# A change to a kernel

A Trainium2 kernel in raw Bass. Each change is traced through the code before it is run; then its result is given, and at the end why.

## The inputs

From the reference program:

~~~python
kernel_name = 'mk_recurrent_d1_jaxref_r8_bcf1b4'
_drawn_inputs = setup_inputs
def setup_inputs(seed: int=0):
    np.random.seed(seed)
    _w = jnp.asarray
    def _L0_attn_setup():
        import jax, jax.numpy as jnp
        import numpy as np
        import math
        B, T, D = (4, 512, 128)
        H, DK, DV, C = (8, 128, 128, 64)
        def _rms_norm(x, eps=1e-06):
            return x * jax.lax.rsqrt(jnp.mean(x * x, axis=-1, keepdims=True) + eps)
        key = jax.random.key(seed)
        ks = jax.random.split(key, 7)
        s = 0.02
        return {'x': jax.random.normal(ks[0], (B, T, D), jnp.float32), 'Wq': jax.random.normal(ks[1], (H * DK, D), jnp.float32) * s, 'Wk': jax.random.normal(ks[2], (H * DK, D), jnp.float32) * s, 'Wv': jax.random.normal(ks[3], (H * DV, D), jnp.float32) * s, 'Wg': jax.random.normal(ks[4], (H, D), jnp.float32) * s, 'bg': jnp.full((H,), 3.0, jnp.float32), 'Wo': jax.random.normal(ks[5], (D, H * DV), jnp.float32) * s, 'qk_gain': jnp.asarray(4.0, jnp.float32)}
    _L0_attn_in = _L0_attn_setup()
    def _L0_ffn_setup():
        import jax, jax.numpy as jnp
        import numpy as np
        DIM = 128
        def _reference_tuple_inner(x, W_r, W_k, W_v, mu_r, mu_k):
            B, T, C = x.shape
            x_prev = jnp.concatenate([jnp.zeros((B, 1, C), x.dtype), x[:, :-1, :]], axis=1)
            xr = mu_r * x + (1.0 - mu_r) * x_prev
            xk = mu_k * x + (1.0 - mu_k) * x_prev
            r = jax.nn.sigmoid(jnp.einsum('btc,dc->btd', xr, W_r))
            k = jnp.einsum('btc,dc->btd', xk, W_k)
            k_act = jnp.square(jax.nn.relu(k))
            out = r * jnp.einsum('btc,dc->btd', k_act, W_v)
            new_state = x[:, -1, :]
            return (out, new_state)
        key = jax.random.key(seed)
        ks = jax.random.split(key, 6)
        B, T, C = (8, 256, DIM)
        x = jax.random.normal(ks[0], (B, T, C), dtype=jnp.float32)
        s = 1.0 / np.sqrt(C)
        W_r = jax.random.uniform(ks[1], (C, C), jnp.float32, -s, s)
        W_k = jax.random.uniform(ks[2], (C, C), jnp.float32, -s, s)
        W_v = jax.random.uniform(ks[3], (C, C), jnp.float32, -s, s)
        mu_r = jax.random.uniform(ks[4], (C,), jnp.float32)
        mu_k = jax.random.uniform(ks[5], (C,), jnp.float32)
        return {'x': x, 'W_r': W_r, 'W_k': W_k, 'W_v': W_v, 'mu_r': mu_r, 'mu_k': mu_k}
    _L0_ffn_in = _L0_ffn_setup()
    _d = {'L0_attn_x': _L0_attn_in['x'], 'L0_attn_Wq': _L0_attn_in['Wq'], 'L0_attn_Wk': _L0_attn_in['Wk'], 'L0_attn_Wv': _L0_attn_in['Wv'], 'L0_attn_Wg': _L0_attn_in['Wg'], 'L0_attn_bg': _L0_attn_in['bg'], 'L0_attn_Wo': _L0_attn_in['Wo'], 'L0_attn_qk_gain': _L0_attn_in['qk_gain'], 'L0_ffn_W_r': _L0_ffn_in['W_r'], 'L0_ffn_W_k': _L0_ffn_in['W_k'], 'L0_ffn_W_v': _L0_ffn_in['W_v'], 'L0_ffn_mu_r': _L0_ffn_in['mu_r'], 'L0_ffn_mu_k': _L0_ffn_in['mu_k']}
    _x0 = _d['L0_attn_x']
    _d['L0_attn_x'] = jax.random.normal(jax.random.fold_in(jax.random.key(seed), 1), (16, 512, 128), dtype=_x0.dtype)
    del _x0
    return _d
def setup_inputs(seed=0):
    import zlib
    import numpy as np
    out = dict(_drawn_inputs(seed))
    spreads = {'L0_attn_bg': (3.0, 0.6)}
    factors = {'L0_attn_Wg': 42.917}
    for name, (base, spread) in spreads.items():
        noise = np.random.default_rng([zlib.crc32(name.encode()), seed]).standard_normal(out[name].shape)
        drawn = base * np.exp(spread * noise) if base else spread * noise
        out[name] = jnp.asarray(drawn.astype(out[name].dtype))
    for name, factor in factors.items():
        out[name] = (out[name] * factor).astype(out[name].dtype)
    return out
~~~

## The kernel

This version passes the check below. Parts that the changes do not touch are left out, as marked.

~~~python
from contextlib import ExitStack
import numpy as np
import concourse.bass as bass
from concourse import mybir
F32 = mybir.dt.float32
F32R = mybir.dt.float32r
BF16 = mybir.dt.bfloat16
ALU = mybir.AluOpType
ACT = mybir.ActivationFunctionType
AX = mybir.AxisListType
P = 128
CH = 64
BANK = 512
# ... lines 14 to 16 left out
def build(nc, x, Wq, Wk, Wv, Wg, bg, Wo, gain, Wr, Wkf, Wvf, mu_r, mu_k, out):
    NSEQ, T, D = x.shape
    H = Wg.shape[0]
    DK = Wq.shape[0] // H
    NT = T // P
    HW = H * D
    HB = BANK // D
# ... lines 24 to 26 left out
    with ExitStack() as ctx:
# ... lines 28 to 33 left out
        def sem(name):
            return ctx.enter_context(nc.semaphore(name))
# ... lines 36 to 47 left out
        mask = sb("mask", [P, CH])
        ident = sb("ident", [P, P])
# ... lines 50 to 58 left out
        xs = pair("xs", [P, NT, D])
# ... lines 60 to 98 left out
        k_rms = pair("k_rms", [P, HW])
        p_q = pair("p_q", [P, H, P])
        p_dec = sb("p_dec", [P, H, P])
        own = pair("own", [P, H, CH])
# ... lines 103 to 105 left out
        att = pair("att", [P, H, P])
# ... lines 107 to 109 left out
        SC = bank("SC", 2)
        BK = [bank("BK0"), bank("BK1")]
        OUT = bank("OUT")
        MI = bank("MI")
        SCh = SC[:, :].rearrange("p (h s) -> p h s", h=H)
# ... lines 115 to 120 stand in the diff
        pick_ready = sem("pick_ready")
        small_ready = sem("small_ready")
        setup_filled = sem("setup_filled")
# ... lines 124 to 129 left out
        xn_ready = sem("xn_ready")
        xT_filled = sem("xT_filled")
        xT_ready = sem("xT_ready")
        xhi_ready = sem("xhi_ready")
        xlo_ready = sem("xlo_ready")
# ... lines 135 to 147 left out
        krelu_ready = sem("krelu_ready")
# ... lines 149 to 152 left out
        ffn_ready = sem("ffn_ready")
# ... lines 154 to 165 left out
        partsT_ready = sem("partsT_ready")
        krms_filled = sem("krms_filled")
        krms_ready = sem("krms_ready")
        qrms_filled = sem("qrms_filled")
        pq_ready = sem("pq_ready")
        vscale_done = sem("vscale_done")
        vscaled_ready = sem("vscaled_ready")
        pdec_ready = sem("pdec_ready")
        scores_filled = sem("scores_filled")
        own_ready = sem("own_ready")
        mask_ready = sem("mask_ready")
# ... lines 177 to 181 left out
        att_a_ready = sem("att_a_ready")
        att_b_ready = sem("att_b_ready")
        attT_filled = sem("attT_filled")
        attT_ready = sem("attT_ready")
# ... lines 186 to 188 left out
        state_ready = sem("state_ready")
        sg_ready = sem("sg_ready")
        outT_filled = sem("outT_filled")
        y_ready = sem("y_ready")
        block = ctx.enter_context(nc.Block())
        def need(eng, s, n):
            if not (isinstance(n, int) and n <= 0):
                eng.wait_ge(s, n)
        def job(s, j, k):
            return 2 * HB + 6 + s * 32 + (0, 6, 12, 22)[j] + k
        def tile_job(s, j, k):
            if j > 0:
                return job(s, j - 1, k)
            if isinstance(s, int) and s == 0:
                return 2 * HB + k
            return job(s - 1, NT - 1, k)
        def p_job(s, h):
            if isinstance(s, int) and s == 0:
                return h
            return job(s - 1, 2 + h // HB, 6 + h % HB)
        def sequences(eng, run):
            run(0, 0, False)
            run(1, 1, False)
            with eng.Fori(1, NSEQ // 2 - 1) as i:
                run(i * 2, 0, False)
                run(i * 2 + 1, 1, False)
            run(NSEQ - 2, 0, False)
            run(NSEQ - 1, 1, True)
        SPLIT_JOBS = (0, 1, 2, 3, 7, 8, 9, 10)
        def split_dst(n, hi):
            cols = {0: 0, 1: BANK, 2: HW, 3: HW + BANK, 9: 2 * HW, 10: 2 * HW + BANK}
            if n in cols:
                t, c = (w_hi if hi else w_lo), cols[n]
            else:
                t, c = (a_hi if hi else a_lo), (n - 7) * BANK
            return t[:, c:c + BANK]
        @block.sync
        def _(sp):
            sp.dma_start(xs[0][:, :, :], x[0].rearrange("(j p) d -> p j d", p=P)).then_inc(x_in[0], 16)
            sp.dma_start(wq_in, Wq.rearrange("(h e) c -> e h c", h=H)).then_inc(weights_in, 16)
            sp.dma_start(wk_in, Wk.rearrange("(h e) c -> e h c", h=H)).then_inc(weights_in, 16)
            sp.dma_start(wv_in[:, :, :], Wv.rearrange("(h e) c -> e h c", h=H)).then_inc(weights_in, 16)
            sp.dma_start(wo_in[:, :], Wo).then_inc(weights_in, 16)
            sp.dma_start(wg_in[:, :], Wg).then_inc(weights_in, 16)
            for n, w in enumerate((Wr, Wkf, Wvf)):
                sp.dma_start(ffn_in[:, n, :], w).then_inc(weights_in, 16)
            sp.dma_start(bg_all[:, :], bg.partition_broadcast(P)).then_inc(weights_in, 16)
            sp.dma_start(gain_all[:, :], gain.partition_broadcast(P)).then_inc(weights_in, 16)
            sp.dma_start(mu[:, 0:1], mu_r.rearrange("(p o) -> p o", o=1)).then_inc(weights_in, 16)
# ... lines 238 to 250 stand in the diff
            sp.wait_ge(y_out, 16 * NSEQ)
        NWEIGHTS = 16 * 12
        @block.tensor
        def _(pe):
# ... lines 255 to 257 left out
            for n in range(11):
                need(pe, setup_read, n - 1)
                pb = PJ[n % 2]
                if n < 4:
                    w = (wq_in, wk_in)[n // 2]
                    for i in range(HB):
                        last = pe.transpose(pb[:, i * D:(i + 1) * D], w[:, (n % 2) * HB + i, :], ident[:, :])
                elif n < 6:
                    for i in range(HB):
                        h = (n - 4) * HB + i
                        last = pe.transpose(pb[:, i * D:(i + 1) * D], wo_in[:, h * D:(h + 1) * D], ident[:, :])
                elif n == 6:
                    for i in range(3):
                        pe.transpose(pb[:, i * D:(i + 1) * D], ffn_in[:, i, :], ident[:, :])
                    last = pe.transpose(pb[:, 3 * D:3 * D + H], wg_in[:, :], ident[0:H, 0:H])
                elif n < 9:
# ... lines 274 to 283 left out
            def xT_stage(s, par):
                pe.wait_ge(xn_ready, s + 1)
                for j in range(NT):
                    last = pe.transpose(MI[:, j * P:(j + 1) * P], xn[par][:, j, :], ident[:, :])
                last.then_inc(xT_filled, 1)
            def z_stage(s, par):
                pe.wait_ge(xhi_ready, s + 1)
                for j in range(NT):
                    last = pe.matmul(MI[:, j * H:(j + 1) * H], xT[par][:, 1 + j * P:1 + (j + 1) * P],
                                     small_wT[:, 3 * D:3 * D + H], start=True, stop=True)
                last.then_inc(z_filled, 1)
# ... lines 295 to 300 left out
            def r_stage(s):
                pe.wait_ge(decay_ready, s + 1)
                pe.wait_ge(xrk_ready, s + 1)
                pe.matmul(MI[:, :], small_wT[:, 0:D], xr[:, :], start=True, stop=True).then_inc(r_filled, 1)
            def k_stage(s):
                pe.wait_ge(rexp_ready, s + 1)
# ... lines 307 to 313 stand in the diff
                need(pe, proj_read, n - 1)
                for i, (lhsT, rhs) in enumerate(hi_lo_pairs):
                    last = pe.matmul(PJ_of(n), lhsT, rhs, start=(i == 0), stop=(i == len(hi_lo_pairs) - 1))
# ... lines 317 to 320 left out
            def p_stage(s, par, hs, first_job):
                pe.wait_ge(xlo_ready, s + 1)
                for i, h in enumerate(hs):
# ... lines 324 to 327 left out
            def project(par, j, first_job, ks):
                t = slice(j * P, (j + 1) * P)
                for k in ks:
                    parity_of[0] = k % 2
                    cols = slice(k * BANK, (k + 1) * BANK)
                    product(first_job + k, [(xT_hi[par][:, t], w_hi[:, cols]), (xT_hi[par][:, t], w_lo[:, cols]),
                                            (xT_lo[par][:, t], w_hi[:, cols])])
            def spread(dst, j0, b):
                for i in range(HB):
# ... lines 337 to 342 stand in the diff
                if j == 0:
                    need(pe, y_ready, s)
                for h in range(H):
                    if h % HB == 0:
                        pe.wait_ge(attT_ready, g * 2 + 1 + h // HB)
                    last = pe.matmul(OUT[:, j * P:(j + 1) * P], vp[j % 2][:, h * D:(h + 1) * D],
                                     attT[j % 2][:, h, :], start=(j == 0 and h == 0), stop=(h == H - 1))
                last.then_inc(av_done, 1)
            def finish(s):
                pe.wait_ge(sg_ready, s + 1)
                for j in range(NT):
                    last = pe.transpose(OUT[:, j * P:(j + 1) * P], sgT[:, j * P:(j + 1) * P], ident[:, :])
# ... lines 355 to 357 left out
            z_stage(0, 0)
            gate_stage(0)
            r_stage(0)
            k_stage(0)
            p_stage(0, 0, range(H), 0)
            project(0, 0, 2 * HB, range(6))
            def run(s, par, last_s):
                for j in range(NT):
# ... lines 366 to 415 stand in the diff
                        for h in range(H):
                            if h % HB == 0:
                                pe.wait_ge(pdec_ready, s * 6 + 2 * (j - 1) + h // HB + 1)
                            last = pe.matmul(OUT[:, j * P:(j + 1) * P], state[:, h, :], p_dec[:, h, :],
                                             start=(h == 0), stop=False)
                        last.then_inc(cross_done, 1)
                    if nxt:
# ... lines 423 to 437 stand in the diff
                        p_stage(s + 1, 1 - par, (0, 1), job(s, j, 6))
                        r_stage(s + 1)
                        p_stage(s + 1, 1 - par, (2,), job(s, j, 8))
                        k_stage(s + 1)
# ... lines 442 to 454 stand in the diff
        def _(act):
            for n in SPLIT_JOBS:
                act.wait_ge(setup_filled, n + 1)
                act.activation(split_dst(n, True), PJ[n % 2][:, :], ACT.Copy).then_inc(setup_hi, 1)
            def norm_stage(s):
                act.wait_ge(var_ready, s + 1)
                act.activation(ln_var[:, :], mean_var[:, :, 1], ACT.Ln, bias=eps[:, 0:1]).then_inc(lnvar_done, 1)
                act.wait_ge(lnvar_done, s + 1)
                act.activation(rstd[:, :], ln_var[:, :], ACT.Exp, scale=-0.5).then_inc(rstd_ready, 1)
            def xT_stage(s, par):
                act.wait_ge(xT_filled, s + 1)
                act.activation(xT[par][:, 1:1 + T], MI[:, :], ACT.Copy).then_inc(xT_ready, 1)
                act.activation(xT_hi[par][:, :], MI[:, :], ACT.Copy).then_inc(xhi_ready, 1)
            def mix_stage(s, par):
                act.wait_ge(xT_ready, s + 1)
                act.wait_ge(small_ready, 2)
                need(act, xrk_ready, s)
                act.activation(mix_r[:, :], xT[par][:, 0:T], ACT.Copy, scale=one_minus_mu[:, 0:1]).then_inc(mix_ready, 1)
                act.activation(mix_k[:, :], xT[par][:, 0:T], ACT.Copy, scale=one_minus_mu[:, 1:2]).then_inc(mix_ready, 1)
            def gate_log_stage(s):
                act.wait_ge(zneg_ready, s + 1)
                act.activation(z_l1p[:, :, :], z_neg[:, :, :], ACT.Exp).then_inc(zexp_done, 1)
                act.wait_ge(zexp_done, s + 1)
                act.activation(z_l1p[:, :, :], z_l1p[:, :, :], ACT.Ln, bias=1.0).then_inc(zl1p_ready, 1)
# ... lines 479 to 484 left out
            def r_stage(s):
                act.wait_ge(r_filled, s + 1)
                need(act, rone_done, s)
                act.activation(r_exp[:, :], MI[:, :], ACT.Exp, scale=-1.0).then_inc(rexp_ready, 1)
            def k_stage(s):
                act.wait_ge(k_filled, s + 1)
                act.activation(k_relu[:, :], MI[:, :], ACT.Relu).then_inc(krelu_ready, 1)
                act.wait_ge(krelu_ready, s + 1)
                need(act, v_filled, s)
                act.activation(k_act[:, :], k_relu[:, :], ACT.Square).then_inc(kact_ready, 1)
            def f_stage(s):
                act.wait_ge(ffn_ready, s + 1)
                act.activation(f_exp[:, :], ffn[:, :], ACT.Exp, scale=-1.0).then_inc(fexp_ready, 1)
            def p_stage(s, par, hs, first_job):
                for i, h in enumerate(hs):
                    act.wait_ge(proj_filled, first_job + i + 1)
                    act.activation(p_raw[par][:, h, :], PJ[h % 2][:, :], ACT.Copy).then_inc(proj_read, 1)
            def squares(b, first_job, k):
                act.wait_ge(proj_filled, first_job + k + 1)
                for i in range(HB):
                    last = act.activation(squared[:, k * HB + i, :], PJ[k % 2][:, i * D:(i + 1) * D], ACT.Square,
                                          accum_out=ssq[b][:, k * HB + i:k * HB + i + 1])
                last.then_inc(proj_read, 1)
            def rms_stage(b, first_job, count):
                act.wait_ge(proj_read, first_job + 4)
                act.activation(ln_ms[:, :], ssq[b][:, :], ACT.Ln, bias=eps[:, 1:2], scale=1.0 / DK)\
                    .then_inc(lnms_done, 1)
                act.wait_ge(lnms_done, count)
                act.activation(rms[b][:, :], ln_ms[:, :], ACT.Exp, scale=-0.5).then_inc(rms_ready, 1)
            def v_stage(b, first_job, tiles_done):
                need(act, av_done, tiles_done)
                for k in (4, 5):
                    act.wait_ge(proj_filled, first_job + k + 1)
                    act.activation(vp[b][:, (k - 4) * BANK:(k - 3) * BANK], PJ[k % 2][:, :], ACT.Copy)\
                        .then_inc(proj_read, 1)
            act.preload_act_table_set("natural_log_exp_and_others")
            act.wait_ge(small_ready, 2)
            norm_stage(0)
            xT_stage(0, 0)
            mix_stage(0, 0)
            gate_log_stage(0)
            decay_stage(0, 0)
            r_stage(0)
            k_stage(0)
            p_stage(0, 0, range(H), 0)
            for k in range(4):
                squares(0, 2 * HB, k)
            rms_stage(0, 2 * HB, 1)
            v_stage(0, 2 * HB, 0)
            def attT_stage(b, g):
                for half in range(2):
                    act.wait_ge(attT_filled, g * 2 + half + 1)
                    act.activation(attT[b][:, half * HB:(half + 1) * HB, :],
                                   SCh[:, half * HB:(half + 1) * HB, :], ACT.Copy).then_inc(attT_ready, 1)
            def run(s, par, last_s):
                for j in range(NT):
# ... lines 541 to 569 stand in the diff
                    if j == 1:
                        f_stage(s)
                    if j == 2 and not last_s:
                        decay_stage(s + 1, 1 - par)
                        p_stage(s + 1, 1 - par, (0, 1), job(s, j, 6))
                        r_stage(s + 1)
                        p_stage(s + 1, 1 - par, (2,), job(s, j, 8))
                        k_stage(s + 1)
                        p_stage(s + 1, 1 - par, (3,), job(s, j, 9))
                    if j == 3 and not last_s:
                        p_stage(s + 1, 1 - par, range(HB, H), job(s, j, 6))
            sequences(act, run)
            attT_stage(1, NSEQ * NT - 1)
        @block.vector
        def _(dve):
# ... lines 585 to 587 left out
            for b in range(2):
                dve.memset(xT[b][:, 0:1], 0.0)
                dve.memset(att[b][:, :, :], 0.0)
# ... lines 591 to 593 left out
            dve.memset(span[0:CH, 0, :], 1.0)
            dve.memset(span[:, 1, :], 1.0)
            dve.memset(span[CH:P, 2, 0:CH], 1.0).then_inc(consts_ready, 1)
            dve.wait_ge(weights_in, NWEIGHTS)
            dve.tensor_scalar(one_minus_mu[:, :], mu[:, :], -1.0, 1.0, ALU.mult, ALU.add).then_inc(small_ready, 1)
            def norm_stats(s, par, loads):
                dve.wait_ge(x_in[par], loads)
                for j in range(NT):
                    last = dve.bn_stats(stats[:, j, :], xs[par][:, j, :])
                last.then_inc(stats_done, 1)
                dve.wait_ge(stats_done, s + 1)
                dve.memset(scratch[:, :], 0.0)
                for j in range(NT):
                    last = dve.bn_aggr(mean_var[:, j, :], stats[:, j, :])
                last.then_inc(var_ready, 1)
            def norm_stage(s, par):
                dve.wait_ge(var_ready, s + 1)
                dve.wait_ge(rstd_ready, s + 1)
                for j in range(NT):
                    last = dve.tensor_scalar(xn[par][:, j, :], xs[par][:, j, :], mean_var[:, j, 0:1],
                                             rstd[:, j:j + 1], ALU.subtract, ALU.mult)
                last.then_inc(xn_ready, 1)
            def xlo_stage(s, par):
                dve.wait_ge(xhi_ready, s + 1)
                dve.tensor_tensor(xT_lo[par][:, :], xT[par][:, 1:1 + T], xT_hi[par][:, :].bitcast(F32),
                                  ALU.subtract).then_inc(xlo_ready, 1)
            def mix_stage(s, par):
                dve.wait_ge(mix_ready, s * 2 + 2)
                need(dve, k_filled, s)
                dve.scalar_tensor_tensor(xr[:, :], xT[par][:, 1:1 + T], mu[:, 0:1], mix_r[:, :], ALU.mult, ALU.add)
                dve.scalar_tensor_tensor(xk[:, :], xT[par][:, 1:1 + T], mu[:, 1:2], mix_k[:, :], ALU.mult, ALU.add)\
                    .then_inc(xrk_ready, 1)
            def z_stage(s):
                dve.wait_ge(z_filled, s + 1)
                dve.tensor_tensor(zb[:, :, :], MI[:, 0:NT * H].rearrange("p (j h) -> p j h", j=NT),
                                  bg_all[:, :].rearrange("p (o h) -> p o h", o=1).broadcast_to([P, NT, H]), ALU.add)\
                    .then_inc(zb_done, 1)
                dve.wait_ge(zb_done, s + 1)
                dve.scalar_tensor_tensor(z_neg[:, :, :], zb[:, :, :], -1.0, zb[:, :, :], ALU.mult, ALU.min)\
                    .then_inc(zneg_ready, 1)
# ... lines 634 to 638 left out
            def r_stage(s, half):
                if half == 0:
                    dve.wait_ge(rexp_ready, s + 1)
                    need(dve, ffn_ready, s)
                    dve.tensor_scalar(r_sig[:, :], r_exp[:, :], 1.0, None, ALU.add).then_inc(rone_done, 1)
                    dve.wait_ge(rone_done, s + 1)
                t = slice(half * HALF, (half + 1) * HALF)
                dve.reciprocal(r_sig[:, t], r_sig[:, t]).then_inc(rsig_done, 1)
            def v_stage(s):
                dve.wait_ge(v_filled, s + 1)
                dve.wait_ge(rsig_done, s * 2 + 2)
                dve.tensor_tensor(ffn[:, :], MI[:, :], r_sig[:, :], ALU.mult).then_inc(ffn_ready, 1)
            def f_stage(s, half):
                if half == 0:
                    dve.wait_ge(fexp_ready, s + 1)
                    dve.tensor_scalar(f_exp[:, :], f_exp[:, :], 1.0, None, ALU.add).then_inc(fone_done, 1)
                    dve.wait_ge(fone_done, s + 1)
                t = slice(half * HALF, (half + 1) * HALF)
                dve.reciprocal(f_exp[:, t], f_exp[:, t]).then_inc(fsig_done, 1)
            def silu_stage(s, par):
                dve.wait_ge(fsig_done, s * 2 + 2)
                dve.tensor_tensor(gT[par][:, :], ffn[:, :], f_exp[:, :], ALU.mult).then_inc(gT_ready, 1)
            def split_factors(b, count):
                dve.wait_ge(rms_ready, count)
                need(dve, partsT_filled, count - 1)
                dve.tensor_scalar(rms[b][:, 0:H], rms[b][:, 0:H], gain_all[:, 0:1], None, ALU.mult).then_inc(gained, 1)
                dve.wait_ge(gained, count)
                dve.tensor_copy(parts[:, 0:NR], rms[b][:, :]).then_inc(split_step, 1)
                dve.wait_ge(split_step, count * 4 - 3)
                dve.tensor_tensor(res1[:, :], rms[b][:, :], parts[:, 0:NR], ALU.subtract).then_inc(split_step, 1)
                dve.wait_ge(split_step, count * 4 - 2)
                dve.tensor_copy(parts[:, NR:2 * NR], res1[:, :]).then_inc(split_step, 1)
                dve.wait_ge(split_step, count * 4 - 1)
# ... lines 672 to 677 stand in the diff
                if n in SPLIT_JOBS:
                    dve.wait_ge(setup_hi, SPLIT_JOBS.index(n) + 1)
                    last = dve.tensor_tensor(split_dst(n, False), PJ[n % 2][:, :], split_dst(n, True).bitcast(F32),
                                             ALU.subtract)
                elif n < 6:
# ... lines 683 to 687 left out
            norm_stage(0, 0)
            xlo_stage(0, 0)
            z_stage(0)
            gate_stage(0)
            mix_stage(0, 0)
            split_factors(0, 1)
            r_stage(0, 0)
            def run(s, par, last_s):
                first = isinstance(s, int) and s == 0
                for j in range(NT):
# ... lines 698 to 700 left out
                    dve.tensor_copy(partsT[b][:, :], MI16[:, 0:P]).then_inc(partsT_ready, 1)
                    if j == 0 and not first:
                        dve.wait_ge(av_done, g)
                        dve.wait_ge(gT_ready, s)
                        dve.tensor_tensor(sgT[:, :], OUT[:, :], gT[1 - par][:, :], ALU.mult).then_inc(sg_ready, 1)
                    if j == 0:
                        dve.wait_ge(proj_read, p_job(s, H - 1) + 1)
                    for half in range(2):
# ... lines 709 to 739 stand in the diff
                    dve.tensor_reduce(total[:, :], own[b][:, :, :], AX.X, ALU.add).then_inc(total_done, 1)
                    dve.wait_ge(total_done, g + 1)
                    dve.reciprocal(inv_total[b][:, :], total[:, :]).then_inc(inv_ready, 1)
# ... lines 743 to 753 stand in the diff
                        for half in range(2):
                            dve.wait_ge(incr_filled, s * 6 + 2 * j + half + 1)
                            if j == 0:
                                last = dve.tensor_copy(
                                    state[:, half * HB:(half + 1) * HB, :].rearrange("p h d -> p (h d)"),
                                    BK[half][:, :])
                            else:
                                if half == 0:
                                    dve.wait_ge(state_ready, s * 6 + 2 * j)
                                for i in range(HB):
                                    h = half * HB + i
                                    last = dve.scalar_tensor_tensor(
# ... lines 766 to 783 stand in the diff
                return v[:, :].rearrange("p (h o) -> p h o", o=1).broadcast_to([P, H, CH])
            sequences(dve, run)
            dve.wait_ge(av_done, NSEQ * NT)
# ... lines 787 to 795 stand in the diff
            pool.memset(ident16[:, :], 0.0)
            pool.memset(mask[:, :], 0.0)
            pool.memset(pick[:, :, :], 0.0).then_inc(pick_ready, 1)
            pool.wait_ge(pick_ready, 1)
            for m in (ident, ident16):
                pool.affine_select(out=m[:, :], in_=m[:, :], compare_op=ALU.not_equal, fill=1.0, base=0,
                                   pattern=[[-1, P]], channel_multiplier=1).then_inc(pick_ready, 1)
            for a in range(2):
                pool.wait_ge(pick_ready, 3 + a)
                rows = mask[a * CH:(a + 1) * CH, :]
                pool.affine_select(out=rows, in_=rows, compare_op=ALU.is_ge, fill=MASKED, base=0,
                                   pattern=[[-1, CH]], channel_multiplier=1).then_inc(pick_ready, 1)
# ... lines 808 to 812 left out
            def run(s, par, last_s):
                for j in range(NT):
# ... lines 815 to 818 left out
                    need(pool, att_b_ready, g)
                    if j < NT - 1:
                        pool.wait_ge(rms_ready, g + 1)
                        need(pool, incr_filled, s * 6 + 2 * j)
                        pool.tensor_tensor(v_scale[:, :], rms[b][:, H:NR], decay[par][:, 1, j, :], ALU.mult)\
# ... lines 824 to 826 left out
                        for half in range(2):
                            hs = slice(half * HB, (half + 1) * HB)
                            cs = slice(half * BANK, (half + 1) * BANK)
                            pool.tensor_tensor(
                                v_scaled[:, cs].rearrange("p (h d) -> p h d", h=HB),
                                vp[b][:, cs].rearrange("p (h d) -> p h d", h=HB),
                                v_scale[:, hs].rearrange("p (h o) -> p h o", o=1).broadcast_to([P, HB, D]),
                                ALU.mult).then_inc(vscaled_ready, 1)
                    if j > 0:
                        need(pool, cross_done, s * 3 + j - 1)
                        for half in range(2):
                            pool.wait_ge(pq_ready, g * 2 + half + 1)
                            hs = slice(half * HB, (half + 1) * HB)
                            pool.tensor_tensor(
                                p_dec[:, hs, :].rearrange("p h (a t) -> p (h a) t", a=2),
# ... lines 842 to 851 stand in the diff
                                       .broadcast_to([CH, H, CH]), ALU.mult).then_inc(att_b_ready, 1)
            sequences(pool, run)
_INS = ["x", "Wq", "Wk", "Wv", "Wg", "bg", "Wo", "gain", "Wr", "Wkf", "Wvf", "mu_r", "mu_k"]
# ... lines 855 to 871 left out
~~~

## The check

Each version is built for the chip and then run in the instruction-level simulator with its race detector on. The run must end, and the outputs must be finite and agree with the reference within bounds. A version can fail by a data race, a semaphore race, a deadlock, NaN or inf, wrong values, a read of memory that it has not written, or a refusal by the build. The simulator fills memory that was never written with NaN and refuses most reads of bytes that still belong to an earlier tile.

## Change 1, to the kernel above

~~~diff
--- before.py
+++ after.py
@@ -115,6 +115,7 @@
         MI16 = MI[:, :].bitcast(BF16)
         weights_in = sem("weights_in")
         x_in = [sem("x_in0"), sem("x_in1")]
+        residual_in = sem("residual_in")
         y_out = sem("y_out")
         zeroed = sem("zeroed")
         consts_ready = sem("consts_ready")
@@ -238,13 +239,16 @@
             sp.dma_start(mu[:, 1:2], mu_k.rearrange("(p o) -> p o", o=1)).then_inc(weights_in, 16)
             sp.dma_start(xs[1][:, :, :], x[1].rearrange("(j p) d -> p j d", p=P)).then_inc(x_in[1], 16)
             def run(s, par, last):
-                if isinstance(s, int) and s == 0:
-                    return
-                sp.wait_ge(y_ready, s)
-                if not last:
-                    sp.dma_start(xs[1 - par][:, :, :],
-                                 x[s + 1].rearrange("(j p) d -> p j d", p=P)).then_inc(x_in[1 - par], 16)
-                sp.dma_start(out[s - 1].rearrange("(j p) d -> p j d", p=P), y[:, :, :]).then_inc(y_out, 16)
+                known = isinstance(s, int)
+                if not (known and s + 2 >= NSEQ):
+                    sp.wait_ge(xn_ready, s + 1)
+                    sp.dma_start(xs[par][:, :, :], x[s + 2].rearrange("(j p) d -> p j d", p=P))\
+                        .then_inc(x_in[par], 16)
+                if not (known and s == 0):
+                    sp.wait_ge(y_ready, s)
+                    sp.dma_start(out[s - 1].rearrange("(j p) d -> p j d", p=P), y[:, :, :]).then_inc(y_out, 16)
+                    sp.wait_ge(y_out, s * 16)
+                sp.dma_start(y[:, :, :], x[s].rearrange("(j p) d -> p j d", p=P)).then_inc(residual_in, 16)
             sequences(sp, run)
             sp.wait_ge(y_ready, NSEQ)
             sp.dma_start(out[NSEQ - 1].rearrange("(j p) d -> p j d", p=P), y[:, :, :]).then_inc(y_out, 16)
@@ -307,7 +311,7 @@
                 pe.matmul(MI[:, :], small_wT[:, D:2 * D], xk[:, :], start=True, stop=True).then_inc(k_filled, 1)
             def v_stage(s):
                 pe.wait_ge(kact_ready, s + 1)
-                pe.wait_ge(partsT_ready, s * NT + 2)
+                pe.wait_ge(partsT_ready, s * NT + 1)
                 pe.matmul(MI[:, :], small_wT[:, 2 * D:3 * D], k_act[:, :], start=True, stop=True)\
                     .then_inc(v_filled, 1)
             def product(n, hi_lo_pairs):
@@ -337,6 +341,13 @@
                     last = pe.matmul(dst[:, i * P:(i + 1) * P], pick[:, j0 + i, :], partsT[b % 2][:, :],
                                      start=True, stop=True)
                 return last
+            def turn(b, g):
+                pe.wait_ge(att_a_ready, g + 1)
+                pe.wait_ge(att_b_ready, g + 1)
+                for half in range(2):
+                    for h in range(half * HB, (half + 1) * HB):
+                        last = pe.transpose(SC[:, h * P:(h + 1) * P], att[b][:, h, :], ident[:, :])
+                    last.then_inc(attT_filled, 1)
             def attend(s, par, j):
                 g = s * NT + j
                 pe.wait_ge(proj_read, tile_job(s, j, 5) + 1)
@@ -366,50 +377,49 @@
                     g = s * NT + j
                     nxt = not (last_s and j == NT - 1)
                     np_, nj = (par, j + 1) if j < NT - 1 else (1 - par, 0)
+                    if nxt:
+                        if j == NT - 1:
+                            pe.wait_ge(xlo_ready, s + 2)
+                        project(np_, nj, job(s, j, 0), (0,))
                     pe.wait_ge(parts_ready, g + 1)
-                    if j == 2 and not last_s:
+                    if j == 0:
+                        pe.wait_ge(krelu_ready, s + 1)
+                        need(pe, partsT_ready, g)
+                    elif j == 1:
+                        pe.wait_ge(ffn_ready, s + 1)
+                    elif j == 2 and not last_s:
                         pe.wait_ge(xhi_ready, s + 2)
                     elif j == 3 and not last_s:
                         pe.wait_ge(krelu_ready, s + 2)
-                    elif j == 2:
-                        pe.wait_ge(ffn_ready, s + 1)
-                    elif j == 0 and isinstance(s, int) and s == 0:
-                        pe.wait_ge(krelu_ready, 1)
                     else:
                         pe.wait_ge(partsT_ready, g)
                     pe.transpose(MI16[:, 0:P], parts[:, :], ident16[:, :]).then_inc(partsT_filled, 1)
-                    if nxt:
-                        if j == NT - 1:
-                            pe.wait_ge(xlo_ready, s + 2)
-                        project(np_, nj, job(s, j, 0), (0,))
+                    if not (isinstance(s, int) and s == 0 and j == 0):
+                        turn((j + 1) % 2, g - 1)
+                    if nxt:
+                        project(np_, nj, job(s, j, 0), (1,))
                     pe.wait_ge(partsT_ready, g + 1)
-                    need(pe, attT_ready, g * 2)
+                    if j > 0:
+                        pe.wait_ge(state_ready, s * 6 + 2 * j)
                     for half in range(2):
-                        spread(SC[:, half * BANK:(half + 1) * BANK], half * HB, j).then_inc(qrms_filled, 1)
+                        spread(BK[half][:, :], half * HB, j).then_inc(qrms_filled, 1)
                     if j > 0:
                         attend(s, par, j - 1)
                     elif not (isinstance(s, int) and s == 0):
                         attend(s - 1, 1 - par, NT - 1)
-                    if j > 0:
-                        pe.wait_ge(state_ready, s * 6 + 2 * j)
-                    else:
-                        need(pe, krms_ready, g * 2)
                     for half in range(2):
-                        spread(BK[half][:, :], H + half * HB, j).then_inc(krms_filled, 1)
-                    if nxt:
-                        project(np_, nj, job(s, j, 0), (1,))
-                    if j == 1:
-                        v_stage(s)
+                        spread(SC[:, half * BANK:(half + 1) * BANK], H + half * HB, j).then_inc(krms_filled, 1)
+                    if nxt:
+                        project(np_, nj, job(s, j, 0), (2,))
                     if j == 2 and not last_s:
                         z_stage(s + 1, 1 - par)
                     for half in range(2):
                         pe.wait_ge(pq_ready, g * 2 + half + 1)
+                        pe.wait_ge(krms_ready, g * 2 + half + 1)
                         for h in range(half * HB, (half + 1) * HB):
                             last = pe.matmul(SC[:, h * P:(h + 1) * P], p_q[j % 2][:, h, :],
                                              xT[par][:, 1 + j * P:1 + (j + 1) * P], start=True, stop=True)
                         last.then_inc(scores_filled, 1)
-                    if nxt:
-                        project(np_, nj, job(s, j, 0), (2,))
                     if j == 0 and not (isinstance(s, int) and s == 0):
                         finish(s - 1)
                     if j > 0:
@@ -423,15 +433,16 @@
                         project(np_, nj, job(s, j, 0), (3,))
                     if j < NT - 1:
                         for half in range(2):
-                            pe.wait_ge(krms_ready, g * 2 + half + 1)
                             pe.wait_ge(vscaled_ready, s * 6 + 2 * j + half + 1)
                             pe.matmul(BK[half][:, :], xn[par][:, j, :],
                                       v_scaled[:, half * BANK:(half + 1) * BANK], start=True, stop=True)\
                                 .then_inc(incr_filled, 1)
                     if nxt:
                         project(np_, nj, job(s, j, 0), (4, 5))
+                    if j == 0:
+                        v_stage(s)
                     if j == 1 and not last_s:
-                        pe.wait_ge(ffn_ready, s + 1)
+                        pe.wait_ge(partsT_ready, g + 1)
                         xT_stage(s + 1, 1 - par)
                     if j == 2 and not last_s:
                         gate_stage(s + 1)
@@ -442,13 +453,8 @@
                         p_stage(s + 1, 1 - par, (3,), job(s, j, 9))
                     if j == 3 and not last_s:
                         p_stage(s + 1, 1 - par, range(HB, H), job(s, j, 6))
-                    pe.wait_ge(att_a_ready, g + 1)
-                    pe.wait_ge(att_b_ready, g + 1)
-                    for half in range(2):
-                        for h in range(half * HB, (half + 1) * HB):
-                            last = pe.transpose(SC[:, h * P:(h + 1) * P], att[j % 2][:, h, :], ident[:, :])
-                        last.then_inc(attT_filled, 1)
             sequences(pe, run)
+            turn(1, NSEQ * NT - 1)
             attend(NSEQ - 1, 1, NT - 1)
             finish(NSEQ - 1)
         @block.scalar
@@ -541,29 +547,31 @@
                     g = s * NT + j
                     nxt = not (last_s and j == NT - 1)
                     nb = (j + 1) % 2
+                    if nxt:
+                        squares(nb, job(s, j, 0), 0)
                     if not (isinstance(s, int) and s == 0 and j == 0):
                         attT_stage(nb, g - 1)
                     if nxt:
-                        squares(nb, job(s, j, 0), 0)
+                        squares(nb, job(s, j, 0), 1)
                     for half in range(2):
                         act.wait_ge(krms_filled, g * 2 + half + 1)
-                        act.activation(k_rms[j % 2][:, half * BANK:(half + 1) * BANK], BK[half][:, :], ACT.Copy)\
-                            .then_inc(krms_ready, 1)
-                    if j == 1 and not last_s:
+                        act.activation(k_rms[j % 2][:, half * BANK:(half + 1) * BANK],
+                                       SC[:, half * BANK:(half + 1) * BANK], ACT.Copy).then_inc(krms_ready, 1)
+                    if nxt:
+                        squares(nb, job(s, j, 0), 2)
+                    if j == 0 and not last_s:
                         norm_stage(s + 1)
                     if j == 2 and not last_s:
                         mix_stage(s + 1, 1 - par)
                     if nxt:
-                        squares(nb, job(s, j, 0), 1)
-                        squares(nb, job(s, j, 0), 2)
-                        if j == 2 and not last_s:
-                            gate_log_stage(s + 1)
                         squares(nb, job(s, j, 0), 3)
-                        rms_stage(nb, job(s, j, 0), g + 2)
+                    if j == 2 and not last_s:
+                        gate_log_stage(s + 1)
                     act.wait_ge(shifted_ready, g + 1)
                     act.activation(own[j % 2][:, :, :], own[j % 2][:, :, :], ACT.Exp, scale=SCALE)\
                         .then_inc(exp_ready, 1)
                     if nxt:
+                        rms_stage(nb, job(s, j, 0), g + 2)
                         v_stage(nb, job(s, j, 0), g)
                     if j == 1 and not last_s:
                         xT_stage(s + 1, 1 - par)
@@ -672,6 +680,7 @@
                 dve.tensor_tensor(res2[:, :], res1[:, :], parts[:, NR:2 * NR], ALU.subtract).then_inc(split_step, 1)
                 dve.wait_ge(split_step, count * 4)
                 dve.tensor_copy(parts[:, 2 * NR:3 * NR], res2[:, :]).then_inc(parts_ready, 1)
+            y_flat = y[:, :, :].rearrange("p j d -> p (j d)")
             norm_stats(0, 0, 16)
             for n in range(11):
                 dve.wait_ge(setup_filled, n + 1)
@@ -709,31 +718,41 @@
                         dve.wait_ge(qrms_filled, g * 2 + half + 1)
                         hs = slice(half * HB, (half + 1) * HB)
                         dve.tensor_tensor(p_q[b][:, hs, :], p_raw[par][:, hs, j * P:(j + 1) * P],
-                                          SCh[:, hs, :], ALU.mult)\
+                                          BK[half][:, :].rearrange("p (h t) -> p h t", h=HB), ALU.mult)\
                             .then_inc(pq_ready, 1)
+                    if j == 0:
+                        if not last_s:
+                            norm_stats(s + 1, 1 - par, x_loads(s, par))
+                        r_stage(s, 1)
+                    if j == 1:
+                        if not last_s:
+                            norm_stage(s + 1, 1 - par)
+                        v_stage(s)
+                    if j == 2:
+                        if not last_s:
+                            xlo_stage(s + 1, 1 - par)
+                            z_stage(s + 1)
+                        f_stage(s, 0)
+                    if j == 3:
+                        f_stage(s, 1)
+                        if not last_s:
+                            r_stage(s + 1, 0)
                     dve.wait_ge(krms_ready, g * 2 + 2)
                     dve.wait_ge(scores_filled, g * 2 + 2)
                     kr = k_rms[b][:, :].rearrange("p (h s) -> p h s", h=H)
                     dve.tensor_tensor(own[b][0:CH, :, :], SCh[0:CH, :, 0:CH], kr[0:CH, :, 0:CH], ALU.mult)
                     dve.tensor_tensor(own[b][CH:P, :, :], SCh[CH:P, :, CH:P], kr[CH:P, :, CH:P], ALU.mult)\
                         .then_inc(own_ready, 1)
-                    dve.tensor_tensor(att[b][CH:P, :, 0:CH], SCh[CH:P, :, 0:CH], kr[CH:P, :, 0:CH], ALU.mult)
-                    if j == 1 and not last_s:
-                        norm_stats(s + 1, 1 - par, x_loads(s, par))
-                    if j == 2 and not last_s:
-                        z_stage(s + 1)
-                        mix_stage(s + 1, 1 - par)
+                    dve.wait_ge(own_ready, g + 1)
+                    dve.tensor_tensor(own[b][:, :, :], own[b][:, :, :],
+                                      mask[:, :].rearrange("p (o s) -> p o s", o=1).broadcast_to([P, H, CH]),
+                                      ALU.add).then_inc(mask_ready, 1)
                     dve.wait_ge(mask_ready, g + 1)
                     dve.tensor_reduce(top[:, :], own[b][:, :, :], AX.X, ALU.max).then_inc(top_done, 1)
                     dve.wait_ge(top_done, g + 1)
                     dve.tensor_tensor(own[b][:, :, :], own[b][:, :, :], over(top), ALU.subtract)\
                         .then_inc(shifted_ready, 1)
-                    if not (last_s and j == NT - 1):
-                        split_factors((j + 1) % 2, g + 2)
-                    if j == 1 and not last_s:
-                        norm_stage(s + 1, 1 - par)
-                    if j == 1:
-                        v_stage(s)
+                    dve.tensor_tensor(att[b][CH:P, :, 0:CH], SCh[CH:P, :, 0:CH], kr[CH:P, :, 0:CH], ALU.mult)
                     if j == 2 and not last_s:
                         gate_stage(s + 1)
                     dve.wait_ge(exp_ready, g + 1)
@@ -743,11 +762,16 @@
                     dve.wait_ge(inv_ready, g + 1)
                     dve.tensor_tensor(att[b][0:CH, :, 0:CH], own[b][0:CH, :, :], over(inv_total[b])[0:CH, :, :],
                                       ALU.mult).then_inc(att_a_ready, 1)
+                    if not (last_s and j == NT - 1):
+                        split_factors((j + 1) % 2, g + 2)
+                    if j == 2 and not last_s:
+                        mix_stage(s + 1, 1 - par)
+                    if j == 3:
+                        silu_stage(s, par)
                     if j == 0 and not first:
                         dve.wait_ge(outT_filled, s)
-                        need(dve, y_out, s * 16 - 16)
-                        dve.tensor_tensor(y[:, :, :].rearrange("p j d -> p (j d)"), OUT[:, :],
-                                          xs[1 - par][:, :, :].rearrange("p j d -> p (j d)"), ALU.add)\
+                        dve.wait_ge(residual_in, s * 16)
+                        dve.tensor_tensor(y_flat, OUT[:, :], y_flat, ALU.add)\
                             .then_inc(y_ready, 1)
                     if j < NT - 1:
                         dve.wait_ge(decay_ready, s + 1)
@@ -766,18 +790,6 @@
                                         state[:, h, :], state[:, h, :], decay[par][:, 0, j, h:h + 1],
                                         BK[half][:, i * D:(i + 1) * D], ALU.mult, ALU.add)
                             last.then_inc(state_ready, 1)
-                    if j == 0:
-                        r_stage(s, 1)
-                    if j == 1:
-                        if not last_s:
-                            xlo_stage(s + 1, 1 - par)
-                        f_stage(s, 0)
-                    if j == 2:
-                        f_stage(s, 1)
-                    if j == 3:
-                        silu_stage(s, par)
-                        if not last_s:
-                            r_stage(s + 1, 0)
             def x_loads(s, par):
                 return s * 8 + (16 if par == 0 else 24)
             def over(v):
@@ -787,9 +799,8 @@
             dve.wait_ge(gT_ready, NSEQ)
             dve.tensor_tensor(sgT[:, :], OUT[:, :], gT[1][:, :], ALU.mult).then_inc(sg_ready, 1)
             dve.wait_ge(outT_filled, NSEQ)
-            dve.wait_ge(y_out, 16 * (NSEQ - 1))
-            dve.tensor_tensor(y[:, :, :].rearrange("p j d -> p (j d)"), OUT[:, :],
-                              xs[1][:, :, :].rearrange("p j d -> p (j d)"), ALU.add).then_inc(y_ready, 1)
+            dve.wait_ge(residual_in, 16 * NSEQ)
+            dve.tensor_tensor(y_flat, OUT[:, :], y_flat, ALU.add).then_inc(y_ready, 1)
         @block.gpsimd
         def _(pool):
             pool.memset(ident[:, :], 0.0)
@@ -842,10 +853,10 @@
                                 p_q[b][:, hs, :].rearrange("p h (a t) -> p (h a) t", a=2),
                                 q_decay[par][:, j, hs, :].rearrange("p h (a o) -> p (h a) o", o=1)
                                 .broadcast_to([P, 2 * HB, CH]), ALU.mult).then_inc(pdec_ready, 1)
-                    pool.wait_ge(own_ready, g + 1)
-                    pool.tensor_tensor(own[b][:, :, :], own[b][:, :, :],
-                                       mask[:, :].rearrange("p (o s) -> p o s", o=1).broadcast_to([P, H, CH]),
-                                       ALU.add).then_inc(mask_ready, 1)
+                    if j > 0:
+                        pool.wait_ge(pdec_ready, s * 6 + 2 * j)
+                    else:
+                        pool.wait_ge(vscaled_ready, s * 6 + 2)
                     pool.wait_ge(inv_ready, g + 1)
                     pool.tensor_tensor(att[b][CH:P, :, CH:P], own[b][CH:P, :, :],
                                        inv_total[b][CH:P, :].rearrange("p (h o) -> p h o", o=1)
~~~

### Trace

1. The diff, hunk by hunk.
- New semaphore `residual_in`.
- SP: `xs[par]` is refilled with `x[s + 2]` after `xn_ready`. `y` is preloaded with `x[s]` and signals `residual_in`. SP now waits on `y_out` between the store and the reload.
- PE `v_stage`: the wait becomes `partsT_ready, s * NT + 1`.
- New `turn(b, g)`: transposes `att` into SC and increments `attT_filled`.
- PE `run`: job 0 moves to the front. The waits ahead of the MI16 transpose are rewritten for each `j`. q factors are spread into BK and k factors into SC, and jobs 1 and 2 move.
- PE tail of a tile: the `krms_ready` wait before the increments moves to the scores. `v_stage(s)` moves from `j == 1` to the end of `j == 0`. `xT_stage` waits on `partsT_ready`, and a final `turn` follows the sequences.
- ACT: `squares` is reordered, `k_rms` is read from SC, `norm_stage` moves to `j == 0`, and `rms_stage` moves after the exp.
- DVE: `p_q` reads BK. The stage calls move to just after the `p_q` loop. The mask add comes here from Pool, `split_factors` moves later, and the residual is added in place in `y`.
- Pool: the mask add goes. Waits on its own `pdec_ready` or `vscaled_ready` come in.

2. SP, `xs`. At s=0 it waits `xn_ready` 1 and loads `x[2]` into `xs[0]`. At s=13, the last Fori trip, it loads `x[15]`; s=14 and 15 skip the load. Does `x_loads` still match? For s=0 it gives 16 on `x_in[1]` (the first load). For s=1 it gives 8+24=32 on `x_in[0]`, and for s=2 16+16=32 on `x_in[1]`. These agree. Does anything else read `xs` after `xn`? The residual add was the later reader, and it now uses `y_flat`. Nothing printed remains.

3. SP, `y`. At s=0, `y` gets `x[0]` and `residual_in` becomes 16. DVE in run(1), j=0, waits `residual_in` 16, adds, and sets `y_ready` 1. SP run(1) waits `y_ready` 1, stores, waits `y_out` 16, then loads `x[1]` for 32. At the end, DVE waits 256, which SP run(15) supplies. `y_ready` 16 then releases the last store. The `sp.wait_ge(y_out, s * 16)` line keeps the reload off a store still in flight.

4. Tile g=0 (s=0, j=0) on PE. Job 14 needs `proj_read` 13, and ACT's prologue reads jobs 0 to 13. The MI transpose waits `krelu_ready` 1, which ACT's prologue `k_stage(0)` gives. `turn` is skipped. q factors go into BK, and k factors go into SC after `partsT_ready` 1. The scores overwrite SC only after `pe.wait_ge(krms_ready, g * 2 + half + 1)`. The question is whether half 0's score matmuls meet ACT still copying half 1. `SC` holds 1024 columns, so half 0 and half 1 are different banks, and each half has its own count. Closed.

5. BK at g=0. DVE reads BK for `p_q` and increments `pq_ready`. PE waits `pq_ready` 1 and 2 before the scores, and the increments into BK come later on PE. The dropped `krms_ready` wait there guarded an ACT read of BK that no longer exists.

6. The mask add on DVE. Pool fills `mask` before its part of the `pick_ready` count. Which count PE waits for, and through it DVE, falls in omitted lines, so no fault can be rested on it. Both inputs are in SBUF and start at partition 0, and the broadcast is a free-dimension one. The result is ordered by `own_ready` and `mask_ready`.

7. The rest of g=0. ACT's `norm_stage(1)` waits `var_ready` 2, which DVE gives in `norm_stats(1, ...)` at j=0 after `x_in[1]` 16. DVE passes `scores_filled` 2, `exp_ready` 1 and `inv_ready` 1. ACT's `rms_stage` gives `rms_ready` 2, so `split_factors(1, 2)` gives `parts_ready` 2. Pool waits `vscaled_ready` 2, which it raised itself. PE then issues `v_stage(0)`: `kact_ready` 1 and `partsT_ready` 1 are both reachable, so `v_filled` reaches 1. MI now holds the FFN product, waiting to be read by DVE. g=0 runs through on every engine.

8. Tile g=1 (s=0, j=1) on PE. The order is job 0, then `parts_ready` 2, then:
`elif j == 1: pe.wait_ge(ffn_ready, s + 1)`, that is, `ffn_ready` 1.
Only afterwards come the MI16 transpose (`partsT_filled`), `turn`, and `spread(BK[half][:, :], ...)`, whose increments bring `qrms_filled` to 3 and 4. The wait is needed to protect MI. Who meets it? `ffn_ready` is incremented in DVE's `v_stage`: `dve.tensor_tensor(ffn[:, :], MI[:, :], r_sig[:, :], ALU.mult).then_inc(ffn_ready, 1)`.

9. Where does DVE call `v_stage(0)`? The printed prologue calls `norm_stats`, `norm_stage`, `xlo_stage`, `z_stage`, `gate_stage`, `mix_stage`, `split_factors` and `r_stage`, not `v_stage`. The j=0 block calls only `norm_stats` and `r_stage(s, 1)`. The old call after `split_factors` is removed. The new one is under `if j == 1:`, following the `p_q` loop, whose body begins `dve.wait_ge(qrms_filled, g * 2 + half + 1)`. At g=1 those are waits for 3 and 4.

10. Could `qrms_filled` reach 3 otherwise? At g=0 PE adds two. The third is issued after PE's `ffn_ready` 1 wait. So PE waits for `ffn_ready` 1, which DVE raises only after `qrms_filled` 4, which PE raises only after `ffn_ready` 1. DVE's `tensor_copy` into `partsT` also consumes that same transpose, so DVE has nothing to read even earlier.

11. Could the omitted DVE lines at the top of the tile call `v_stage`? The passing version already called it once per sequence under `j == 1`. A second unchanged call would raise `ffn_ready` twice per sequence, against the `s + 1` counts used throughout. The old order had no cycle: PE's `v_stage` came mid j=1 and its `ffn_ready` waits came later, at j=1's `xT_stage` or at j=2, after the j=1 `qrms_filled` increments. The new DVE position would form no cycle with a wait at j=2, but it does with one before j=1's transpose.

12. Remaining places. ACT at g=1 reads job 0, then waits in `attT_stage` for `attT_filled` 1 from `turn`, which PE cannot reach. Pool can finish its g=0 share and then stalls at g=1 on `pq_ready`. SP waits for `xn_ready` 2, which DVE's `norm_stage(1)` raises only after the same blocked `p_q` loop. No engine can break the cycle.

13. Weighing. The `mask` ordering is undetermined from the printed lines and is only a possibility. The PE–DVE cycle over `ffn_ready` and `qrms_filled` holds on every schedule, in the second tile of the first sequence, before any output is stored. The forecast is a hang.

Verdict before the run: it deadlocks (chance of passing: 3 in 100).

### Result

The version deadlocked.

~~~text
DeadlockException: Deadlock detected!
simulate(): machine quiescent with 25 timeline(s) still parked — deadlock:
  core 0 I-3102: parked on SemWait { wait: SyncWait { sync_type: semaphore, id: 170, ant_name: Some("attT_filled"), wait_mode: sem_ge_imm, wait_value: Some(1), wait_reg: None }, receive_overhead_ns: 8 }
  core 0 I-341: parked on SemWait { wait: SyncWait { sync_type: semaphore, id: 139, ant_name: Some("ffn_ready"), wait_mode: sem_ge_imm, wait_value: Some(1), wait_reg: None }, receive_overhead_ns: 29 }
[cut]
~~~

## Trying a fix

Steps 8 to 10 found it: the parked `ffn_ready` wait for 1 is PE's `j == 1` wait, and `attT_filled` 1 is ACT behind `turn`. DVE must read MI before tile 1's first `partsT_filled` wait; the end of its `j == 0` tile allows this and keeps PE's early product.

~~~diff
--- before.py
+++ after.py
@@ -728,5 +728,4 @@
                         if not last_s:
                             norm_stage(s + 1, 1 - par)
-                        v_stage(s)
                     if j == 2:
                         if not last_s:
@@ -791,4 +790,6 @@
                                         BK[half][:, i * D:(i + 1) * D], ALU.mult, ALU.add)
                             last.then_inc(state_ready, 1)
+                    if j == 0:
+                        v_stage(s)
             def x_loads(s, par):
                 return s * 8 + (16 if par == 0 else 24)
~~~

At tile 0 PE issues the increments, jobs 4 and 5, then its FFN product. DVE can consume them in that order: `state_ready`, then `ffn_ready`, with `rsig_done` already at `s * 2 + 2`. PE's MI wait can then pass, with each count still raised once per sequence. The remaining risks are the `mask` ordering, which rests on left-out lines, and a race in the reordered SC and BK uses that the deadlock hid. The printed waits appear to cover those uses. Chance of passing: 82 in 100.

The patched version passed the check.

The run confirms that the cycle is gone; the patched version was not run on a chip. The patch cures the fault and keeps PE's early FFN product. DVE now waits for `v_filled` before starting tile 1 of each sequence. The cause's "first `partsT_filled` wait" guesses at left-out lines. "each count still raised once per sequence" is false: that holds for `ffn_ready`, but `rsig_done` rises twice and `state_ready` six times.

## Why change 1 failed

The rule comes from the code: an in-order stream must not wait on an increment that needs its own later instruction. Before the change, PE issued `v_stage` at j=1 after the spreads and waited for `ffn_ready` only later, so DVE's call after the `p_q` loop was harmless. A chip would hang too: the Trainium skill's page on debugging hangs lists unsatisfiable semaphore waits as a cause. No chip run was made.

The trace in hindsight. The forecast was right, and steps 8 to 10 decided it. Recounted, job 14 needs `proj_read` 13 and the prologue reads 14 jobs; `residual_in` ends at 16 × 16 = 256; `x_loads` gives 16, 32 and 32 for s=0, 1 and 2.

Step 11 bore on left-out DVE lines and closed them by counting; the message agrees, since `ffn_ready` never reached 1. Step 1 overstates two hunks: the waits ahead of the MI16 transpose are unchanged for `j == 3`, and on DVE `silu_stage` and `mix_stage` are placed after `split_factors`, not just after the `p_q` loop. Neither bears on the cycle. Step 6 left the `mask` ordering open, because no wait on `pick_ready` outside Pool is printed. The patched version keeps the DVE mask add and passes, which settles that doubt for the simulator. The runs named no second fault.

To carry over. When a change moves a stage's producer, its consumer, or a wait on its result in separate engine streams, run the first tiles on both engines by hand and check that the increment waited for does not depend on something the waiting engine issues only later.
